# A change to a kernel

A Trainium2 kernel in Tile. Each change is traced through the code before it is run; then its result is given, and at the end why.

## The inputs

From the reference program:

~~~python
kernel_name = 'mk_cond_seq_d4_seqx_r4_8acaa7'
~~~

The reference program's inputs, by name, type and shape:

~~~text
x: float32 [16, 256, 256]
itok_B_0_15: int32 [16]
itok_B_34_63: int32 [16]
fside_Bx16xSxS_0: float32 [16, 16, 256, 256]
itok_B_0_2: int32 [16]
condB_dt: float32 [16]
mask_Bx1xSxS_bk0: bool [16, 1, 256, 256]
L0_cond_down_W: float32 [64, 256]
L0_cond_down_b: float32 [64]
L0_cond_up_W: float32 [256, 64]
L0_cond_up_b: float32 [256]
L0_cond_expert_W: float32 [16, 64, 64]
L0_cond_expert_b: float32 [16, 64]
L0_cond_domain_emb: float32 [16, 64]
L0_cond_ln_gamma: float32 [256]
L0_cond_ln_beta: float32 [256]
L1_cond_W_ada: float32 [256, 512]
L1_cond_b_ada: float32 [512]
L1_cond_Wq: float32 [256, 256]
L1_cond_bq: float32 [256]
L1_cond_Wk: float32 [256, 256]
L1_cond_bk: float32 [256]
L1_cond_Wv: float32 [256, 256]
L1_cond_bv: float32 [256]
L1_cond_Wo: float32 [256, 256]
L1_cond_bo: float32 [256]
L1_cond_W1: float32 [256, 1024]
L1_cond_b1: float32 [1024]
L1_cond_W2: float32 [1024, 256]
L1_cond_b2: float32 [256]
L1_cond_g2: float32 [256]
L1_cond_beta2: float32 [256]
L2_cond_w1_nr: float32 [256, 256]
L2_cond_b1_nr: float32 [256]
L2_cond_w2_nr: float32 [256, 256]
L2_cond_b2_nr: float32 [256]
L2_cond_w1_tsr: float32 [256, 256]
L2_cond_b1_tsr: float32 [256]
L2_cond_w2_tsr: float32 [256, 256]
L2_cond_b2_tsr: float32 [256]
L2_cond_w1_sr: float32 [256, 512]
L2_cond_b1_sr: float32 [512]
L2_cond_w2_sr: float32 [512, 256]
L2_cond_b2_sr: float32 [256]
L2_cond_w3_sr: float32 [256, 256]
L2_cond_b3_sr: float32 [256]
L2_cond_gamma: float32 [256]
L2_cond_beta: float32 [256]
L3_cond_A_grid: float32 [2, 256, 256]
L3_cond_B_grid: float32 [3, 256, 256]
~~~

## The kernel

This version passes the check below. Parts that the changes do not touch are left out, as marked.

~~~python
import math
from contextlib import ExitStack
import numpy as np
import concourse.bass as bass
import concourse.tile as tile
from concourse import mybir
from concourse._compat import with_exitstack
from concourse.masks import make_identity
F32 = mybir.dt.float32
F32R = mybir.dt.float32r
BF16 = mybir.dt.bfloat16
I32 = mybir.dt.int32
# ... lines 13 to 16 left out
P = 128
B, S, D = 16, 256, 256
NC = S // P
E, A = 16, 64
H, HD = 16, 16
HB = 4
F = 1024
NF = F // P
EPS = 1e-5
# ... lines 26 to 45 left out
def _columns():
    half = D // 2
# ... lines 48 to 59 left out
for _name, _n in (
# ... lines 61 to 70 left out
    ("beta2", NC),
    ("b1_sr", NC),
    ("b2_sr", NC),
    ("b1_branch", 3 * NC),
):
    COLUMN[_name] = (COLUMNS, COLUMNS + _n)
    COLUMNS += _n
SHIFTS = []
# ... lines 79 to 85 stand in the diff
        self.table = None
    def add(self, gen, at, per):
        self.chains.append([gen, (self.after, 1), at, 1.0 / per, None, False])
    def take(self):
        at = min(self.free_at)
        n = self.free_at.index(at)
        self.after = max(self.after, at)
        self.free_at[n] = math.inf
# ... lines 94 to 96 left out
    def use(self, engine, cost, after=0.0):
        end = max(self.clock[engine], self.after, after) + cost
        self.clock[engine] = end
        return end + self.LAG[engine]
    def pe(self, cost, after=0.0):
        self.spent += cost
        return self.use("PE", cost, after)
    def dve(self, cost, after=0.0):
        return self.use("DVE", cost, after)
    def act(self, cost, after=0.0, table=None):
        if table and table != self.table:
            self.table = table
            cost += 1.3
        return self.use("ACT", cost, after)
    def pool(self, cost, after=0.0):
        return self.use("POOL", cost, after)
    def dma(self, cost, after=0.0, queue="SP", issue=0.85):
        issued = self.use(queue, issue, after)
        begin = max(self.clock["DMA"], issued)
        self.clock["DMA"] = begin + cost
        return begin + cost + self.LAG["DMA"]
    def start(self, chain):
        at, n = chain[1]
        return max(at, self.clock["PE"], self.bank(n) if n else 0.0)
    def run(self, shifts=()):
        shifts = list(shifts)
        while self.chains:
            while shifts and shifts[0][0] <= self.clock["PE"]:
                _, name, by = shifts.pop(0)
# ... lines 126 to 130 left out
            now = self.clock["PE"] + 0.05
# ... lines 132 to 136 left out
            self.after, self.spent = max(c[1][0], self.clock["PE"] if not ready else 0.0), 0.0
# ... lines 138 to 148 left out
def chain_kernel(ctx: ExitStack, tc: tile.TileContext, t: dict, out: bass.AP):
# ... lines 150 to 152 left out
    flow = Flow(BANKS)
    const = ctx.enter_context(tc.tile_pool(name="const", bufs=1))
    pp = ctx.enter_context(tc.tile_pool(name="ps", bufs=1, space=PSUM))
    def fixed(name, shape, dtype=F32, pool=const):
        return pool.tile(shape, dtype, name=name, tag=name)
    def load(name, src, shape, dtype=F32, engine=None, pool=const):
        got = fixed(name, shape, dtype, pool)
        (engine or nc.scalar).dma_start(out=got, in_=src)
# ... lines 161 to 166 left out
    def misc(name, shape):
        numbers[name] = n = flow.take()
        return pp.tile(shape, F32, name=name, tag=f"m{n}")
    def free(name, at):
        flow.free_at[numbers.pop(name)] = at
        return at
    SIDES = 3
    xp = ctx.enter_context(tc.tile_pool(name="xp", bufs=2))
    side = ctx.enter_context(tc.tile_pool(name="side", bufs=SIDES))
    vas = [fixed(f"c_va{i}", [P, NC, H // 2, 4, HD]) for i in range(2)]
    for va in vas[::-1]:
        nc.vector.memset(va, 0.0)
    def idle(*columns):
# ... lines 180 to 182 left out
        ps = misc(name, [P, NC * S])
        for n in columns:
            nc.tensor.matmul(ps[:, :n], zeros[:, :P], zeros[:, P : P + n], start=True, stop=True)
        free(name, flow.clock["PE"])
# ... lines 187 to 193 left out
    bq, bk, b1, ln2_g, ln2_b, b1_sr, b2_sr, b_ada = (
        columns(n) for n in ("bq", "bk", "b1", "g2", "beta2", "b1_sr", "b2_sr", "b_ada")
    )
    xs, xts, arrives, freed = {}, {}, {}, {}
    def load_turned(p):
        arrives["t", p] = flow.dma(1.5, freed.get("t", 0.0)) if p else 0.0
        xts[p] = xp.tile([P, 2, NC, S], F32, name=f"xt{p}", tag="xt", bufs=1)
        for i in range(2):
            nc.sync.dma_start(out=xts[p][:, i], in_=t["x_t"][2 * p + i])
    def load_x(b):
        arrives["x", b] = flow.dma(0.8, freed.get(("x", b - 3), 0.0)) if b > 1 else 0.0
        xs[b] = xp.tile([P, NC, D], F32, name=f"x{b}", tag="x", bufs=3)
        nc.sync.dma_start(out=xs[b], in_=t["x"][b])
    load_turned(0)
    load_x(0)
    up = load("up", t["up"], [2 * A, D])
    e_rows = load("e_rows", t["expert_rows"], [E + 2, 2 * A])
    wp = ctx.enter_context(tc.tile_pool(name="wp", bufs=2))
    hp = ctx.enter_context(tc.tile_pool(name="hp", bufs=4))
    w_ada = wp.tile([P, NC, 2 * D], F32, name="w_ada", tag="d_w", bufs=1)
    smalls = hp.tile([P, NC * S], F32, name="smalls", tag="d_ln", bufs=1)
# ... lines 215 to 220 left out
    ident = fixed("ident", [P, P])
# ... lines 222 to 224 left out
    inv_sqrt = fixed("inv_sqrt", [P, NC])
# ... lines 226 to 249 left out
    def load_side(m, after=0.0):
# ... lines 251 to 260 left out
    for i, part in enumerate((64.0, 32.0, 4.0)):
# ... lines 262 to 277 left out
    of = ang.unsqueeze(1).to_broadcast([P, 2, B])
    for part in _two_pi_parts():
        nc.vector.scalar_tensor_tensor(red, turns, -part, of, ALU.mult, ALU.add)
        of = red
# ... lines 282 to 286 left out
        nc.scalar.activation(th, emb, AF.Tanh, scale=0.5)
# ... lines 288 to 293 left out
    for part in (slice(4 * D, 5 * D), slice(0, 4 * D)):
# ... lines 295 to 302 left out
    def load_mask(b):
        m8s[b] = wp.tile([P, NC, S], U8, name=f"m8_{b}", tag="m8", bufs=1)
        nc.sync.dma_start(out=m8s[b], in_=t["mask"][b])
        m8_at[b] = flow.dma(0.3) if b else 0.0
    def spread_mask(b):
        negs[b] = wp.tile([P, NC, S], BF16, name=f"neg{b}", tag="neg", bufs=2)
        nc.gpsimd.tensor_scalar(negs[b], m8s.pop(b), MASKED, None, ALU.mult)
        neg_at[b] = flow.pool(1.6)
# ... lines 311 to 314 left out
    def later(name, src, shape, cost):
        return fixed(name, shape), src, cost
    load_side(1)
    wo = load("wo", chunked(t["Wo"]), [P, NC, D], engine=nc.sync)
    load_side(2)
    WEIGHTS = [
        later("w1", chunked(t["W1"]), [P, NC, F], 2.8),
        later("rows_b", rows(t["rows_b"]), [P, 3 * D + B + 24], 1.2),
        later("w2", chunked(t["W2"]), [P, NF, D], 3.1),
        later("w_sr", chunked(t["w_sr"]), [P, 6, D], 2.4),
        later("grids", chunked(t["grids"]), [P, NC, 7 * S], 4.8),
    ]
    w1, rows_b, w2, w_sr, grids = (got for got, *_ in WEIGHTS)
    b2, ln3_g, ln3_b = (rows_b[:, i * D : (i + 1) * D] for i in range(3))
    dt = rows_b[:, 3 * D : 3 * D + B]
    q_g = fixed("q_g", [P, NC, S])
    w1_sr, w2_sr = w_sr[:, :NC, :], w_sr[:, NC:, :]
    a0_g, p_g, b0_g, b1_g, w_g, g_m, h_m = (grids[:, :, i * S : (i + 1) * S] for i in range(7))
    def take_stats(name, src, after, hurry=False):
        mv = xp.tile([P, NC, 2], F32, name=f"mv{name}", tag="mv", bufs=12)
        for c in range(NC):
            st = xp.tile([P, 6], F32, name=f"st{name}_{c}", tag="st", bufs=4)
            nc.vector.bn_stats(st, src[:, c, :])
            nc.vector.bn_aggr(mv[:, c, :], st)
        at = flow.dve(1.06, after)
        rs = xp.tile([P, NC], F32, name=f"rs{name}", tag="rs", bufs=12)
        if hurry:
            nc.vector.tensor_scalar(rs, mv[:, :, 1], EPS, None, ALU.add)
            at = flow.dve(0.2)
        else:
            nc.gpsimd.tensor_scalar(rs, mv[:, :, 1], EPS, None, ALU.add)
            at = flow.pool(0.3, at)
        nc.gpsimd.tensor_tensor(rs, rs, inv_sqrt, ALU.pow)
        return (mv, rs, name), flow.pool(0.75, at)
    def normalized(dst, src, stat, first=False):
        mv, rs, name = stat
        if first or max(flow.clock["DVE"], flow.clock["POOL"]) <= flow.clock["ACT"] + 0.3:
            for c in range(NC):
                nc.vector.tensor_scalar(
                    dst[:, c, :], src[:, c, :], mv[:, c, 0:1], rs[:, c : c + 1], ALU.subtract, ALU.mult
                )
            return flow.dve(0.65, flow.clock["POOL"])
        nb = xp.tile([P, NC], F32, name=f"nb{name}", tag="nb", bufs=4)
        nc.vector.scalar_tensor_tensor(nb, mv[:, :, 0], -1.0, rs, ALU.mult, ALU.mult)
        at = flow.dve(0.2, flow.clock["POOL"])
        for c in range(NC):
            nc.scalar.activation(
                dst[:, c, :], src[:, c, :], AF.Identity, bias=nb[:, c : c + 1], scale=rs[:, c : c + 1]
            )
        return flow.act(0.97, at)
    def normalized_affine(dst, src, stat, gamma, beta, tmp, hurry=False):
        if hurry:
            mv, rs, _ = stat
            for c in range(NC):
                nc.vector.scalar_tensor_tensor(
                    tmp[:, c, :], src[:, c, :], mv[:, c, 0:1], gamma, ALU.subtract, ALU.mult
                )
                nc.vector.scalar_tensor_tensor(
                    dst[:, c, :], tmp[:, c, :], rs[:, c : c + 1], beta, ALU.mult, ALU.add
                )
            return flow.dve(2.1)
        at = normalized(tmp, src, stat)
        both = [P, NC, D]
        nc.gpsimd.tensor_tensor(tmp, tmp, gamma.unsqueeze(1).to_broadcast(both), ALU.mult)
        nc.gpsimd.tensor_tensor(dst, tmp, beta.unsqueeze(1).to_broadcast(both), ALU.add)
        return flow.pool(2.7, at)
    def transposed(ps, src):
        for k in range(NC):
            for c in range(NC):
                nc.tensor.transpose(
                    ps[:, k, c * P : (c + 1) * P], src[:, c, k * P : (k + 1) * P], ident
                )
        return flow.pe(0.47)
    def taken_up(dst, ps, after):
        if flow.clock["DVE"] + 0.6 <= flow.clock["ACT"] + 0.56:
            nc.vector.tensor_copy(dst, ps)
            return flow.dve(0.6, after)
        nc.scalar.copy(dst, ps)
        return flow.act(0.56, after)
    e_add = fixed("e_add", [2 * A, B // 2])
    ada = fixed("ada", [P, 4, B])
    done = set()
    ready, ys, stats2, lns, hts, stats3, biases = {}, {}, {}, {}, {}, {}, {}
    def expert_bias():
        ps_b = misc("ps_b", [2 * A, B // 2])
# ... lines 400 to 404 left out
        return free("ps_b", flow.dve(0.2, flow.pe(0.5)))
    ps_a = {}
    def condition():
        ps_a[0] = misc("ps_a", [P, 4, B])
# ... lines 409 to 418 left out
    def conditioned():
        nc.vector.tensor_tensor(ada, ps_a.pop(0), b_ada.unsqueeze(2).to_broadcast([P, 4, B]), ALU.add)
        nc.vector.tensor_scalar(ada[:, :2, :], ada[:, :2, :], 1.0, None, ALU.add)
        free("ps_a", flow.dve(0.35))
    def add_mask(m):
        both = [P, HB, NC * S]
        nc.gpsimd.dma_start(
            out=sides[m].rearrange("p (h c) k -> p h (c k)", h=HB),
            in_=negs[m // 4].rearrange("p c k -> p (c k)").unsqueeze(1).to_broadcast(both),
            accum_op=ALU.add,
        )
        return flow.dma(5.2, side_at[m], "POOL", 1.38)
    adapted, summed = {}, {}
    def biased(b):
        x = xs[b]
# ... lines 434 to 439 stand in the diff
            yield arrives.get(("t", p), 0.0)
            parts = [slice(i * A, (i + 1) * A) for i in range(2)]
            w, xt = e_ws.pop(p), xts.pop(p)
            ps_h = misc(f"p_h{p}", [2 * A, S])
            freed["t"] = flow.clock["PE"] + 1.3
            for k in range(NC):
                for i in range(2):
                    nc.tensor.matmul(
                        ps_h[parts[i]], w_down[:, k, :], xt[:, i, k, :], start=k == 0, stop=k == NC - 1
                    )
            h1 = xp.tile([2 * A, S], F32, name=f"a_h1{p}", tag="a_h1", bufs=1)
            nc.scalar.activation(h1, ps_h, AF.Gelu, bias=columns("down_b"))
            at = free(f"p_h{p}", flow.act(0.47, flow.pe(1.0), "gelu"))
            if p == 0:
                nc.scalar.dma_start(out=w_ada, in_=chunked(t["W_ada"]))
                nc.scalar.dma_start(out=w_qkv, in_=chunked(t["W_qkv"]))
# ... lines 456 to 461 stand in the diff
                timestep()
                idle(512)
            ps_e = misc(f"p_e{p}", [2 * A, S])
            for i in range(2):
                nc.tensor.matmul(ps_e[parts[i]], w[parts[i]], h1[parts[i]], start=True, stop=True)
            h2 = xp.tile([2 * A, S], F32, name=f"a_h2{p}", tag="a_h2", bufs=1)
            for part in (slice(0, 2 * A),) if p else parts:
                nc.vector.tensor_scalar(h2[part], ps_e[part], e_add[part, p : p + 1], None, ALU.add)
            at = free(f"p_e{p}", flow.dve(0.4, flow.pe(0.58)))
            if p and 2 * p + 2 < B:
                load_turned(p + 1)
                load_expert(p + 1)
            if p:
# ... lines 475 to 481 stand in the diff
                if True:
                    nc.tensor.matmul(
                        ps_u[i][:, c, :], h2[parts[i], c * P : (c + 1) * P], up[parts[i]], start=True, stop=True
                    )
            at = flow.pe(1.0)
            for b in (2 * p, 2 * p + 1):
                if b == 1:
                    yield lambda: ("normal", 0) in done
                x = xs[b]
                nc.vector.tensor_tensor(x, ps_u[b % 2], x, ALU.add)
                adapted[b] = free(f"p_u{b}", flow.dve(0.7, max(at, summed[b])))
                done.add(("adapt", b))
                yield 0.0, 0
    def prepare():
        for b in range(B):
            yield lambda: ("adapt", b) in done
            x, at = xs.pop(b), adapted.pop(b)
# ... lines 499 to 505 left out
            stat, at = take_stats(f"0_{b}", x, at, b == 0)
# ... lines 507 to 512 left out
            tmp = xp.tile([P, NC, D], F32, name=f"b_tmp{b}", tag="b_tmp", bufs=1)
            at = normalized_affine(x, x, stat, ln0_g, ln0_b, tmp, b == 0)
            yield at, 0
            stat, at = take_stats(f"1_{b}", x, at, b == 0)
            freed["x", b] = at + 1.0
            if b == 0:
                conditioned()
                masked.update((m, 0.0) for m in range(4))
            yield at, 0
            if b > 1:
                yield lambda: ("turned", b - 2) in done
# ... lines 524 to 531 stand in the diff
                choose()
                flow.dve(2.2)
                done.add("chosen")
    stacks, first = {}, []
    def stack(b, m, halves, at):
        if (b, m) > (1, 0):
            yield lambda: ("scores", 4 * (b - 1) + 2 * m + 1) in done
        got = wp.tile([P, 2, 3, S], F32R, name=f"c_st{b}_{m}", tag="c_st")
        for e in range(2):
            for r, to, of in ((0, slice(0, 3), slice(0, 3)), (1, slice(1, 3), slice(1, 3)), (1, 0, 3)):
                nc.sync.dma_start(out=got[r::2, e, to].bitcast(F32), in_=halves[e::2, of].bitcast(F32))
                landed = flow.dma((0.5, 0.35, 0.2)[r + (to == 0)], at)
# ... lines 544 to 546 left out
    def project():
        for b in range(B):
            yield lambda: ("normal", b) in done
            ln, at = lns.pop(b)
# ... lines 551 to 553 left out
            ps_t = misc(f"c_t{b}", [P, NC, S])
            at = transposed(ps_t, ln)
            yield at, 0, True
            done.add(("turned", b))
            x_t = wp.tile([P, NC, S], F32, name=f"c_xt{b}", tag="c_xt", bufs=3)
            for k in range(NC):
                nc.scalar.activation(
                    x_t[:, k, :],
                    ps_t[:, k, :],
                    AF.Identity,
                    bias=ada[:, 2 + k, b : b + 1],
                    scale=ada[:, k, b : b + 1],
                )
            yield free(f"c_t{b}", flow.act(0.9, at))
            def through(w, name):
                ps = misc(f"{name}{b}", [P, NC, S])
                for m in range(NC):
                    for k in range(NC):
                        nc.tensor.matmul(
                            ps[:, m, :],
                            w[:, k, m * P : (m + 1) * P],
                            x_t[:, k, :],
# ... lines 576 to 578 left out
                return ps, flow.pe(1.79)
# ... lines 580 to 583 left out
            if b == 0:
                whole = wp.tile([P, 2, 3, S], F32, name="c_qk", tag="c_st").rearrange("p a n q -> p (a n) q")
                qz, k_t = whole[:, :4].rearrange("p (e m) q -> p e m q", m=NC), whole[:, 4:6]
# ... lines 587 to 590 left out
                for m in range(NC):
                    nc.scalar.activation(
                        qz[:, 1, m, :],
                        ps_q[:, m, :],
                        AF.Identity,
                        bias=bqz[:, m : m + 1],
                        scale=columns("odd"),
                    )
                free(f"c_q{b}", flow.act(0.9, flow.dve(0.91, at)))
# ... lines 600 to 604 left out
                for m in range(NC):
                    nc.scalar.activation(k_t[:, m, :], ps_k[:, m, :], AF.Identity, bias=bk[:, m : m + 1])
                free(f"c_k{b}", flow.act(0.73, at))
                first.extend((qz, k_t))
            else:
                halves = [wp.tile([P, 4, S], F32R, name=f"c_qk{b}_{m}", tag="c_qk") for m in range(NC)]
                for name, w, bias, high, low in (("c_q", wq, bq_s, 0, 3), ("c_k", wk, bk, 1, 2)):
# ... lines 612 to 614 left out
                    for m in range(NC):
                        nc.scalar.activation(
                            halves[m][:, high, :], ps_q[:, m, :], AF.Identity, bias=bias[:, m : m + 1]
# ... lines 618 to 620 left out
                    for m in range(NC):
                        nc.vector.scalar_tensor_tensor(
                            halves[m][:, low, :],
                            ps_q[:, m, :],
                            bias[:, m : m + 1],
                            halves[m][:, high, :].bitcast(F32),
                            ALU.add,
                            ALU.subtract,
                        )
                    at = free(f"{name}{b}", flow.dve(0.9, at))
                    yield 0.0
                for m in range(NC):
                    flow.add(stack(b, m, halves[m], at), -9.0, 1e9)
            va = vas[b % 2]
            sums = wp.tile([P, NC, H], F32, name=f"c_sum{b}", tag="c_sum")
            ready[b] = x_t, va, sums
# ... lines 637 to 640 left out
            ps_v = misc(f"c_v{b}", [P, NC, D])
            for c in range(NC):
                for k in range(NC):
                    nc.tensor.matmul(
                        ps_v[:, c, :],
                        x_t[:, k, c * P : (c + 1) * P],
# ... lines 647 to 659 left out
            at = free(f"c_v{b}", flow.dve(0.67, at))
# ... lines 661 to 676 left out
    def weigh():
        at = 0.0
        for m, (b, half, par) in enumerate(QUADS):
# ... lines 680 to 686 left out
            ps = []
# ... lines 688 to 730 left out
            for i in range(4):
# ... lines 732 to 736 left out
                for c in range(NC):
                    nc.vector.tensor_tensor_reduce(
# ... lines 739 to 741 left out
                        scale=-1.0,
# ... lines 743 to 748 left out
                    nc.scalar.activation(
# ... lines 750 to 752 left out
                        bias=mx[:, c : c + 1],
                        scale=-1.0,
                        accum_out=sums[:, c, h : h + 1],
                    )
                    out_ = flow.act(0.49, at, "exp")
# ... lines 758 to 808 left out
    def divide(b, half):
        x_t, _, sums = ready[b]
# ... lines 811 to 822 left out
        at = free(f"c_r{b}_{half}", flow.act(0.29))
# ... lines 824 to 834 left out
        ps_o = misc(f"c_o{b}", [P, NC, D])
# ... lines 836 to 854 left out
        at = flow.pe(2.22)
# ... lines 856 to 860 left out
        at = free(f"c_o{b}", flow.dve(0.67, at))
        stat, at = take_stats(f"2_{b}", y, at)
# ... lines 863 to 865 left out
    def enter():
        for b in range(B):
            yield lambda: ("finish", b) in done
            stat, at = stats2.pop(b)
            yield at, 0
            y = ys[b]
            ln = hp.tile([P, NC, D], F32, name=f"d_ln{b}", tag="d_ln", bufs=1)
            yield normalized(ln, y, stat)
            if b > 1:
                yield lambda: ("widen", b - 2) in done
            ps_t = misc(f"d_t{b}", [P, NC, S])
            at = transposed(ps_t, ln)
            yield at, 0, True
            h_t = hp.tile([P, NC, S], F32, name=f"d_ht{b}", tag="d_ht", bufs=2)
            for k in range(NC):
                nc.scalar.activation(
                    h_t[:, k, :], ps_t[:, k, :], AF.Identity, bias=ln2_b[:, k : k + 1], scale=ln2_g[:, k : k + 1]
# ... lines 883 to 886 left out
            hts[b] = h_t, free(f"d_t{b}", flow.act(0.9, at))
            done.add(("enter", b))
    def feed():
        for b in range(B):
            yield lambda: ("enter", b) in done
            h_t, at = hts.pop(b)
# ... lines 893 to 895 left out
            for j in range(NF // 2):
                ps_f = misc(f"d_f{b}_{j}", [P, 2, S])
                z = hp.tile([P, 2, S], F32, name=f"d_z{b}_{j}", tag="d_z", bufs=4)
                for i in range(2):
                    f = 2 * j + i
                    for k in range(NC):
                        nc.tensor.matmul(
                            ps_f[:, i, :],
# ... lines 904 to 912 left out
                on_act = flow.clock["DVE"] > flow.clock["ACT"] + 0.5
                for i in range(2):
                    f = 2 * j + i
                    if on_act:
                        nc.scalar.activation(z[:, i, :], ps_f[:, i, :], AF.Identity, bias=b1[:, f : f + 1])
                    else:
                        nc.vector.tensor_scalar(z[:, i, :], ps_f[:, i, :], b1[:, f : f + 1], None, ALU.add)
                at = (flow.act if on_act else flow.dve)(0.75 if on_act else 0.79, at)
                nc.scalar.activation(ps_f, z, AF.Tanh, scale=0.851)
# ... lines 922 to 924 left out
                nc.vector.scalar_tensor_tensor(z, ps_f, 1.0, z, ALU.add, ALU.mult)
                at = free(f"d_f{b}_{j}", flow.dve(0.62, at))
                yield 0.0
            yield at
            for c in range(NC):
                ps_o = misc(f"d_o{b}_{c}", [P, D])
                for half in range(2):
                    for f in range(half * NF // 2, (half + 1) * NF // 2):
                        nc.tensor.matmul(
                            ps_o,
# ... lines 935 to 941 left out
                nc.vector.scalar_tensor_tensor(y[:, c, :], ps_o, 0.5, y[:, c, :], ALU.mult, ALU.add)
                at = free(f"d_o{b}_{c}", flow.dve(0.34, max(at, biases[b])))
# ... lines 944 to 947 left out
    ones = fixed("ones", [1, P])
    nc.gpsimd.memset(ones, 1.0)
    chosen = {}
    def choose():
        c_row, c_idx = steer("c", tok[:, 2 * B :], 3)
        is_sr = fixed("is_sr", [P, B])
        nc.vector.tensor_scalar(is_sr, c_row, 3.0, None, ALU.is_equal)
        b1_sel = fixed("b1_sel", [P, B, NC])
        is_c = fixed("is_c", [P, 2, B])
# ... lines 957 to 971 left out
    branch = {}
    def load_branch(b, after=0.0):
        ci = nc.sync.value_load(chosen["idx"][0:1, b : b + 1], min_val=0, max_val=4)
        w = wp.tile([P, NC, 2 * D], F32, name=f"d_w{b}", tag="d_w", bufs=1)
# ... lines 976 to 978 left out
        b_out = wp.tile([P, D], F32, name=f"d_bout{b}", tag="d_bout", bufs=1)
        nc.sync.dma_start(
            out=b_out, in_=t["bl_branch"][bass.ds(ci, 1)].rearrange("e n -> (e n)").partition_broadcast(P)
        )
        flow.dma(1.4, after)
        branch[b] = w[:, :, :D], w[:, :, D:], b_out, flow.dma(0.4, after)
    def end():
        def wide(name):
            return hp.tile([P, NC, S], F32, name=name, tag="h", bufs=3)
        for b in range(B):
            yield lambda: ("feed", b) in done
            b1_sel = chosen["b1"]
            y, at = ys.pop(b)
            named = nc.values_load(chosen["idx"][0:1, b : b + 1])
            yield at
            w_in, w_out, b_out, at_w = branch.pop(b)
            ps_t = misc(f"d_t2{b}", [P, NC, S])
# ... lines 996 to 1016 stand in the diff
                            stop=k == NC - 1,
                        )
# ... lines 1019 to 1025 stand in the diff
            at = flow.act(0.75, 0.0, "gelu")
            with tc.If(named == 3):
                hidden(1, w1_sr)
                bent(1)
# ... lines 1030 to 1063 stand in the diff
                load_branch(b + 1, at_w)
            stats3[b] = y, stat, at
            done.add(("branch", b))
# ... lines 1067 to 1073 stand in the diff
                nc.tensor.matmul(ps[:, :n], ident, w_g[:, 0, :n], start=True, stop=True)
            free("awake", flow.clock["PE"])
        def ends(g):
            return g.rearrange("p c (e j) -> p c e j", j=4)[:, :, 0 : S // 4 : S // 4 - 1, :]
        def outer(g):
            return g[:, :, 0 : S : S - 1]
        edge = [P, NC, 2, 4]
        mid, left, right = (slice(i, i + S - 2) for i in (1, 0, 2))
        yield lambda: ("finish", 0) in done
        edge_r, edge_z, edge_t = (fixed(f"edge_{n}", edge) for n in "rzt")
        for dst, grid, i in ((edge_r, p_g, 0), (edge_t, b1_g, 1), (edge_z, w_g, 2)):
            of = rows_b[:, 3 * D + B + 8 * i : 3 * D + B + 8 * i + 8].rearrange("p (e j) -> p e j", j=4)
            nc.gpsimd.tensor_tensor(dst, ends(grid), of.unsqueeze(1).to_broadcast(edge), ALU.mult)
        nc.gpsimd.tensor_tensor(edge_r, edge_r, edge_t, ALU.add)
        nc.gpsimd.tensor_scalar(a0_g, a0_g, -1.0, None, ALU.mult)
        for e, j in ((0, 0), (1, 3)):
            for dst, grid in ((edge_z, a0_g), (edge_r, b1_g)):
                nc.gpsimd.tensor_tensor(dst[:, :, e, j], dst[:, :, e, j], grid[:, :, e * (S - 1)], ALU.add)
        no_dt = fixed("no_dt", [P, B])
# ... lines 1093 to 1095 left out
        nc.gpsimd.tensor_tensor(q_g, b1_g, p_g, ALU.add)
        nc.gpsimd.tensor_tensor(p_g, b1_g, p_g, ALU.subtract)
        flow.pool(2.5)
        yield 0.0, 0
        for g in (p_g, q_g, w_g):
# ... lines 1101 to 1103 left out
        def edges(engine, name, b, f, table, dst):
            prod = hp.tile(edge, F32, name=f"e_{name}e{b}", tag=f"e_{name}e", bufs=1)
            half = hp.tile([P, NC, 2, 2], F32, name=f"e_{name}h{b}", tag=f"e_{name}h", bufs=1)
            engine.tensor_tensor(prod, ends(f), table, ALU.mult)
            engine.tensor_tensor(half, prod[:, :, :, 0:2], prod[:, :, :, 2:4], ALU.add)
            engine.tensor_tensor(outer(dst), half[:, :, :, 0], half[:, :, :, 1], ALU.add)
        def growth(grow, b):
            nc.scalar.activation(grow, b1_g, AF.Identity, bias=1.0, scale=no_dt[:, b : b + 1])
            return grow, flow.act(0.65)
        def along(ps, w, src, start=False, stop=False):
            for c in range(NC):
                rng = slice(c * P, (c + 1) * P)
                nc.tensor.matmul(
                    ps[:, c, :], w[:, c, rng], src[:, c, :], start=start and c == 0, stop=stop and c == NC - 1
                )
        def across(ps, w, src):
            for c in range(NC):
                near, far = slice(0, 32), slice(P - 32, P)
# ... lines 1122 to 1150 stand in the diff
                across(ps, w_, src)
            along(ps, g_m, a0, stop=True)
            return flow.pe(2.93)
        for b in range(B - 2):
            yield lambda: ("branch", b) in done
            y, stat, at = stats3.pop(b)
            yield at, 0
            at = normalized_affine(y, y, stat, ln3_g, ln3_b, wide(f"e_tmp{b}"))
            yield at, 0
            a0, b0, p, q = (wide(f"e_{n}{b}") for n in ("a0", "b0", "p", "q"))
            grow, at_g = growth(wide(f"e_grow{b}"), b)
            w, o = (wide(f"e_{n}{b}") for n in ("w", "o"))
            nc.gpsimd.tensor_tensor(w, y, w_g, ALU.mult)
            nc.gpsimd.tensor_tensor(a0, y, a0_g, ALU.mult)
            flow.pool(2.54, at)
            yield 0.0, 0
            nc.gpsimd.tensor_tensor(a0[:, :, mid], a0[:, :, mid], w[:, :, right], ALU.add)
            nc.gpsimd.tensor_tensor(a0[:, :, mid], a0[:, :, mid], w[:, :, left], ALU.subtract)
            edges(nc.gpsimd, "z", b, y, edge_z, a0)
            flow.pool(3.35)
            yield 0.0, 0
            nc.gpsimd.tensor_tensor(b0, y, b0_g, ALU.mult)
            at_b = flow.pool(1.27)
            yield 0.0, 0
            nc.gpsimd.tensor_tensor(p, y, p_g, ALU.mult)
            nc.gpsimd.tensor_tensor(q, y, q_g, ALU.mult)
            flow.pool(2.54)
            yield 0.0, 0
            nc.gpsimd.tensor_tensor(w[:, :, mid], p[:, :, right], q[:, :, left], ALU.add)
            edges(nc.gpsimd, "r", b, y, edge_r, w)
            flow.pool(1.97)
            yield at_g, 0
            nc.gpsimd.tensor_tensor(o, y, grow, ALU.mult)
            at_r = flow.pool(1.27, at_g)
            yield at_b
# ... lines 1186 to 1192 stand in the diff
        y, stat, at = stats3.pop(b)
        yield at, 2
        tmp, a0, b0, p, q = (wide(f"e_{x}{b}") for x in ("tmp", "a0", "b0", "p", "q"))
        grow, at_g = growth(wide(f"e_grow{b}"), b)
        w, o = (wide(f"e_{x}{b}") for x in ("w", "o"))
        f, ps_w = (misc(f"{x}{b}", [P, NC, S]) for x in ("e_f", "e_pw"))
        at_f = normalized_affine(f, y, stat, ln3_g, ln3_b, tmp, True)
# ... lines 1200 to 1247 stand in the diff
    flow.add(step(), 4.65, 7.0)
    flow.run(SHIFTS)
def _arrays(inputs):
    v = {k: np.asarray(a) for k, a in inputs.items()}
    l0, l1, l2, l3 = (
        {k[len(p) :]: a for k, a in v.items() if k.startswith(p)} for p in (f"L{i}_cond_" for i in range(4))
    )
    def cols(a):
# ... lines 1256 to 1262 left out
    of = _head_columns()
    for n in ("b_ada", "b1", "g2", "beta2"):
        put(n, cols(l1[n]))
    for n in ("bq", "bk"):
        put(n, cols(l1[n][of]))
    put("b1_sr", cols(l2["b1_sr"][D:]))
    put("b2_sr", cols(l2["b2_sr"]))
    put("b1_branch", np.concatenate([cols(a) for a in (l2["b1_nr"], l2["b1_tsr"], l2["b1_sr"][:D])], 1))
    c[:, COLUMN["down_b"][0]] = np.concatenate([l0["down_b"]] * 2)
    eye = np.eye(A, dtype=np.float32)[None]
    none = np.zeros((D, D), np.float32)
# ... lines 1274 to 1276 left out
    arrays = {
        "tokens": np.concatenate([v["itok_B_0_15"], v["itok_B_34_63"], v["itok_B_0_2"]]),
        "x": v["x"].reshape(B, NC, P, D).transpose(0, 2, 1, 3),
        "x_t": v["x"].transpose(0, 2, 1).reshape(B, NC, P, S).transpose(0, 2, 1, 3),
# ... lines 1281 to 1289 left out
        "expert_rows": np.concatenate(
            [np.pad(l0["expert_b"], ((1, 1), (0, 0))), np.pad(l0["domain_emb"], ((1, 1), (0, 0)), "edge")], 1
# ... lines 1292 to 1295 left out
        "W_qkv": np.concatenate([l1["Wq"][:, of], l1["Wk"][:, of], l1["Wv"]], 1),
        "W_branch": np.stack(
            [
                np.concatenate(w, 1)
                for w in (
# ... lines 1301 to 1303 left out
                    (l2["w1_sr"][:, :D], l2["w3_sr"]),
# ... lines 1305 to 1309 left out
        "w_sr": np.concatenate([l2["w1_sr"][:, D:], l2["w2_sr"]]),
# ... lines 1311 to 1313 left out
def kernel(**inputs):
# ... lines 1315 to 1322 left out
    out = nc.dram_tensor("out", (B, S, D), F32, kind="ExternalOutput").ap()
# ... lines 1324 to 1327 left out
~~~

## The check

Each version is built for the chip and then run in the instruction-level simulator with its race detector on. The run must end, and the outputs must be finite and agree with the reference within bounds. A version can fail by a data race, a semaphore race, a deadlock, NaN or inf, wrong values, a read of memory that it has not written, or a refusal by the build. The simulator fills memory that was never written with NaN and refuses most reads of bytes that still belong to an earlier tile. Tile gives a tile its slot at its first write; tiles of one tag take their slots in the order in which the code first writes them, while other ready work may be reordered; a deadlock over slots is found when the kernel is built.

## Change 1, to the kernel above

~~~diff
--- before.py
+++ after.py
@@ -79,7 +79,7 @@
 class Flow:
     LAG = {"PE": 0.28, "DVE": 0.15, "ACT": 0.15, "POOL": 0.15, "SP": 0.0, "DMA": 3.0}
     def __init__(self, banks):
-        self.clock = dict.fromkeys(self.LAG, 4.2) | {"SP": 17.0, "DMA": 23.0}
+        self.clock = dict.fromkeys(self.LAG, 4.2) | {"SP": 15.0, "DMA": 21.0}
         self.chains = []
         self.after = self.spent = 0.0
         self.free_at = [0.0] * banks
@@ -434,6 +434,11 @@
         nc.gpsimd.tensor_tensor(x, x, up_b.unsqueeze(1).to_broadcast([P, NC, D]), ALU.add)
         summed[b] = flow.pool(1.35, arrives["x", b])
         done.add(("x", b))
+    def lift():
+        for b in range(2, B):
+            yield lambda: b in xs
+            yield arrives["x", b], 0, True
+            biased(b)
     def adapt():
         for p in range(B // 2):
             yield lambda: p in e_ws and (p == 0 or ("normal", 1) in done)
@@ -456,6 +461,7 @@
                 expert_bias()
             if p == 0:
                 biased(0)
+                spread_mask(0)
                 biased(1)
             yield at
             if p == 0:
@@ -475,7 +481,6 @@
                 yield lambda: ("x", 2 * p + 1) in done
             yield at, 2
             if p == 0:
-                spread_mask(0)
                 idle(512)
             ps_u = [misc(f"p_u{2 * p + i}", [P, NC, D]) for i in range(2)]
             for c, i in ((c, i) for i in range(2) for c in range(NC)) if p == 0 else ((c, i) for c in range(NC) for i in range(2)):
@@ -524,8 +529,6 @@
             ln = xp.tile([P, NC, D], F32, name=f"c_ln{b}", tag="c_ln", bufs=2)
             lns[b] = ln, normalized(ln, x, stat, b == 0)
             flow.spent += 1.5
-            for n in (b + 2,) if b + 2 < B else ():
-                biased(n)
             done.add(("normal", b))
             if b == 1:
                 yield 0.0, 0
@@ -996,21 +999,40 @@
             at = transposed(ps_t, y)
             yield at, 0, True
             x_t = wide(f"d_xt{b}")
-            at = free(f"d_t2{b}", taken_up(x_t, ps_t, at))
+            last = b == B - 1
+            if last:
+                nc.scalar.copy(x_t[:, 0, :], ps_t[:, 0, :])
+                nc.vector.tensor_copy(x_t[:, 1, :], ps_t[:, 1, :])
+                at = free(f"d_t2{b}", max(flow.act(0.42, at), flow.dve(0.4, at)))
+            else:
+                at = free(f"d_t2{b}", taken_up(x_t, ps_t, at))
+            def apart(name):
+                if last:
+                    return [misc(f"{name}{b}_{i}", [P, S]) for i in range(NC)]
+                whole = misc(f"{name}{b}", [P, NC, S])
+                return [whole[:, i, :] for i in range(NC)]
+            def freed_(name, at):
+                for i in range(NC) if last else ("",):
+                    free(f"{name}{b}_{i}" if last else f"{name}{b}", at)
+                return at
+            if last:
+                ps_o = apart("d_y")
+                for ps in ps_o:
+                    nc.tensor.matmul(ps, ones, b_out[0:1, :], start=True, stop=False)
+                flow.pe(0.87)
             yield max(at, at_w)
-            by_row = b == B - 1
             biases[b] = 0.0
-            if not by_row:
+            if not last:
                 for c in range(NC):
                     nc.gpsimd.tensor_tensor(y[:, c, :], y[:, c, :], b_out, ALU.add)
                     biases[b] = flow.pool(0.7, at_w)
             hid = [wide(f"d_hid{b}_{j}") for j in range(2)]
-            ps_f = misc(f"d_g{b}", [P, 2, S])
+            ps_f = apart("d_g")
             def hidden(j, w):
                 for m in range(NC):
                     for k in range(NC):
                         nc.tensor.matmul(
-                            ps_f[:, m, :],
+                            ps_f[m],
                             w[:, k, m * P : (m + 1) * P],
                             x_t[:, k, :],
                             start=k == 0,
@@ -1019,7 +1041,7 @@
             def bent(j):
                 for m in range(NC):
                     bias = b1_sr[:, m : m + 1] if j else b1_sel[:, b, m : m + 1]
-                    nc.scalar.activation(hid[j][:, m, :], ps_f[:, m, :], AF.Gelu, bias=bias)
+                    nc.scalar.activation(hid[j][:, m, :], ps_f[m], AF.Gelu, bias=bias)
             hidden(0, w_in)
             yield flow.pe(1.79), 0, True
             bent(0)
@@ -1030,34 +1052,35 @@
                 for m in range(NC):
                     for k in range(4):
                         nc.tensor.matmul(
-                            ps_f[:, m, :],
+                            ps_f[m],
                             w2_sr[:, k, m * P : (m + 1) * P],
                             hid[k // 2][:, k % 2, :],
                             start=k == 0,
                             stop=k == 3,
                         )
                 for m in range(NC):
-                    nc.scalar.activation(hid[0][:, m, :], ps_f[:, m, :], AF.Gelu, bias=b2_sr[:, m : m + 1])
+                    nc.scalar.activation(hid[0][:, m, :], ps_f[m], AF.Gelu, bias=b2_sr[:, m : m + 1])
             gl = hid[0]
-            at = free(f"d_g{b}", at + 0.1)
-            yield 0.0 if by_row else at
-            ps_o = misc(f"d_y{b}", [P, NC, D])
-            if by_row:
-                for c in range(NC):
-                    nc.tensor.matmul(ps_o[:, c, :], ones, b_out[0:1, :], start=c == 0, stop=False)
-                flow.pe(0.87)
-            for c in range(NC):
-                for k in range(NC):
-                    nc.tensor.matmul(
-                        ps_o[:, c, :],
-                        gl[:, k, c * P : (c + 1) * P],
-                        w_out[:, k, :],
-                        start=k == 0 and not by_row,
-                        stop=k == NC - 1 and (c == NC - 1 or not by_row),
-                    )
-            at_w = flow.pe(1.79, at)
+            at = freed_("d_g", at + 0.1)
+            yield at - 0.5 if last else at
+            if not last:
+                ps_y = misc(f"d_y{b}", [P, NC, D])
+                ps_o = [ps_y[:, c, :] for c in range(NC)]
+            for c, k in ((0, 0), (1, 0), (0, 1), (1, 1)) if last else ((0, 0), (0, 1), (1, 0), (1, 1)):
+                nc.tensor.matmul(
+                    ps_o[c],
+                    gl[:, k, c * P : (c + 1) * P],
+                    w_out[:, k, :],
+                    start=k == 0 and not last,
+                    stop=k == NC - 1,
+                )
+            at_w = flow.pe(1.79, at - 0.5 if last else at)
+            if last:
+                stats3[b] = y, ps_o, at_w
+                done.add(("branch", b))
+                return
             yield at_w, 0, True
-            nc.vector.tensor_tensor(y, ps_o, y, ALU.add)
+            nc.vector.tensor_tensor(y, ps_y, y, ALU.add)
             at = free(f"d_y{b}", flow.dve(0.66, max(at_w, biases[b])))
             stat, at = take_stats(f"3_{b}", y, at)
             if b + 1 < B:
@@ -1067,7 +1090,6 @@
     def step():
         def wide(name):
             return hp.tile([P, NC, S], F32, name=name, tag="g", bufs=8)
-        last = []
         def awake(*columns):
             ps = misc("awake", [P, NC * S])
             for n in columns:
@@ -1122,29 +1144,20 @@
                 at, of = (near, far) if c else (far, near)
                 rng = slice(c * P + at.start, c * P + at.stop)
                 nc.tensor.matmul(ps[at, c, :], w[of, 1 - c, rng], src[of, 1 - c, :], start=False, stop=False)
-        def grown(b, ps, w, o, part, cost, at):
-            ps, out_ = ps[:, part, :], o[:, part, :]
-            nc.vector.tensor_tensor(ps, ps, w[:, part, :], ALU.add)
+        def grown(b, ps, w, out_, at):
+            nc.vector.tensor_tensor(ps, ps, w, ALU.add)
             nc.vector.scalar_tensor_tensor(out_, ps, dt[:, b : b + 1], out_, ALU.mult, ALU.add)
-            at = flow.dve(cost, at)
+            at = flow.dve(1.42, at)
             nc.scalar.activation(out_, out_, AF.Relu)
-            flow.dma(0.4 if cost < 1 else 0.8, flow.act(0.54, at))
-            nc.sync.dma_start(out=out[b].rearrange("(c p) d -> p c d", p=P)[:, part, :], in_=out_)
+            flow.dma(0.8, flow.act(0.54, at))
+            nc.sync.dma_start(out=out[b].rearrange("(c p) d -> p c d", p=P), in_=out_)
             return at
-        both = slice(0, NC)
         def on_pool(b, y, p, q, w, at):
             nc.gpsimd.tensor_tensor(p, y, p_g, ALU.mult)
             nc.gpsimd.tensor_tensor(q, y, q_g, ALU.mult)
             nc.gpsimd.tensor_tensor(w[:, :, mid], p[:, :, right], q[:, :, left], ALU.add)
             edges(nc.gpsimd, "r", b, y, edge_r, w)
             return flow.pool(4.5, at)
-        def on_dve(b, f, ps_w, a0):
-            nc.vector.tensor_tensor(ps_w, f, w_g, ALU.mult)
-            nc.vector.tensor_tensor(a0, f, a0_g, ALU.mult)
-            nc.vector.tensor_tensor(a0[:, :, mid], a0[:, :, mid], ps_w[:, :, right], ALU.add)
-            nc.vector.tensor_tensor(a0[:, :, mid], a0[:, :, mid], ps_w[:, :, left], ALU.subtract)
-            edges(nc.vector, "z", b, f, edge_z, a0)
-            return flow.dve(3.2)
         def whole(ps, a0, b0):
             along(ps, h_m, b0, start=True)
             for w_, src in ((h_m, b0), (g_m, a0)):
@@ -1186,7 +1199,7 @@
             ps_d = misc(f"e_d{b}", [P, NC, S])
             at = whole(ps_d, a0, b0)
             yield max(at, at_r), 0, True
-            free(f"e_d{b}", grown(b, ps_d, w, o, both, 1.42, max(at, at_r)))
+            free(f"e_d{b}", grown(b, ps_d, w, o, max(at, at_r)))
             done.add(("step", b))
         b = B - 2
         yield lambda: ("branch", b) in done
@@ -1200,48 +1213,107 @@
         nc.scalar.copy(y, f)
         at_y = flow.act(0.6, at_f)
         nc.vector.tensor_tensor(b0, f, b0_g, ALU.mult)
-        flow.dve(0.66)
+        at_b = flow.dve(0.66)
         at_w = on_pool(b, y, p, q, w, at_y)
-        yield 0.0, 0
-        at = on_dve(b, f, ps_w, a0)
-        free(f"e_pw{b}", at)
-        yield at_g, 0
+        yield flow.clock["DVE"], 0
+        nc.vector.tensor_tensor(ps_w, f, w_g, ALU.mult)
+        nc.vector.tensor_tensor(a0, f, a0_g, ALU.mult)
+        flow.dve(1.36)
+        yield flow.clock["DVE"], 0
+        nc.vector.tensor_tensor(a0[:, :, mid], a0[:, :, mid], ps_w[:, :, right], ALU.add)
+        nc.vector.tensor_tensor(a0[:, :, mid], a0[:, :, mid], ps_w[:, :, left], ALU.subtract)
+        flow.dve(1.36)
+        yield flow.clock["DVE"], 0
+        edges(nc.vector, "z", b, f, edge_z, a0)
+        at_a = free(f"e_pw{b}", flow.dve(0.65))
+        yield max(at_g, flow.clock["DVE"]), 0
         nc.vector.tensor_tensor(o, f, grow, ALU.mult)
         at_r = max(at_w, free(f"e_f{b}", flow.dve(0.66, at_g)))
-        yield at
-        yield lambda: ("branch", B - 1) in done
+        yield at_b
         ps_d = misc(f"e_d{b}", [P, NC, S])
-        at = whole(ps_d, a0, b0)
+        along(ps_d, h_m, b0, start=True)
+        across(ps_d, h_m, b0)
+        flow.pe(1.5)
+        yield at_a
+        across(ps_d, g_m, a0)
+        along(ps_d, g_m, a0, stop=True)
+        at = max(flow.pe(1.43), at_r)
+        yield at, 0, True
+        free(f"e_d{b}", grown(b, ps_d, w, o, at))
         n = B - 1
-        y, stat, at_y = stats3.pop(n)
-        f, ps_w, ps_l = (misc(f"{x}{n}", [P, NC, S]) for x in ("e_f", "e_pw", "e_d"))
-        tmp, b0_, a0_, p_, q_, w_ = (wide(f"e_{x}{n}") for x in ("tmp", "b0", "a0", "p", "q", "w"))
-        grow, o_ = (hp.tile([P, NC, S], F32, name=f"e_{x}{n}", tag="h", bufs=3) for x in ("grow", "o"))
-        grow, at_g = growth(grow, n)
-        awake(256, 256, 256, 256)
-        at_f = normalized_affine(f, y, stat, ln3_g, ln3_b, tmp, True)
-        nc.scalar.copy(y, f)
-        at_y = flow.act(0.6, at_f)
-        nc.vector.tensor_tensor(b0_, f, b0_g, ALU.mult)
-        along(ps_l, h_m, b0_, start=True)
-        across(ps_l, h_m, b0_)
-        flow.pe(1.5, flow.dve(0.66, at_f))
-        at_w = on_pool(n, y, p_, q_, w_, at_y)
-        at_l = on_dve(n, f, ps_w, a0_)
-        across(ps_l, g_m, a0_)
-        along(ps_l, g_m, a0_, stop=True)
-        at_l = flow.pe(1.4, at_l)
-        grown(b, ps_d, w, o, both, 1.42, max(at, at_r))
-        nc.vector.tensor_tensor(o_, f, grow, ALU.mult)
-        flow.dve(0.66, at_g)
+        of_dt = dt[:, n : n + 1]
+        ident_dt = wide("e_id")[:, 0, :P]
+        nc.scalar.activation(ident_dt, ident, AF.Identity, scale=of_dt)
+        edge_l = fixed("edge_l", edge)
+        nc.scalar.activation(edge_l, edge_z, AF.Identity, scale=of_dt)
+        grow, at_g = growth(hp.tile([P, NC, S], F32, name=f"e_grow{n}", tag="h", bufs=3), n)
+        yield lambda: ("branch", n) in done
+        y, ps_y, at_y = stats3.pop(n)
+        tmp, b0, a0, p, q, w = (wide(f"e_{x}{n}") for x in ("tmp", "b0", "a0", "p", "q", "w"))
+        o = hp.tile([P, NC, S], F32, name=f"e_o{n}", tag="h", bufs=3)
+        f = misc(f"e_f{n}", [P, NC, S])
+        awake(*[256] * 8)
+        mv = xp.tile([P, NC, 2], F32, name="mv_last", tag="mv", bufs=12)
+        rs = xp.tile([P, NC], F32, name="rs_last", tag="rs", bufs=12)
         for c in range(NC):
-            grown(n, ps_l, w_, o_, slice(c, c + 1), 0.85, max(at_l, at_w))
+            nc.vector.tensor_tensor(y[:, c, :], ps_y[c], y[:, c, :], ALU.add)
+            free(f"d_y{n}_{c}", flow.dve(0.37, at_y - 0.45 + 0.45 * c))
+            st = xp.tile([P, 6], F32, name=f"st_last{c}", tag="st", bufs=4)
+            nc.vector.bn_stats(st, y[:, c, :])
+            nc.vector.bn_aggr(mv[:, c, :], st)
+            at = flow.dve(0.61)
+            nc.gpsimd.tensor_scalar(rs[:, c : c + 1], mv[:, c, 1:2], EPS, None, ALU.add)
+            nc.gpsimd.tensor_tensor(rs[:, c : c + 1], rs[:, c : c + 1], inv_sqrt[:, :1], ALU.pow)
+            at = flow.pool(1.05, at)
+        for c in range(NC):
+            nc.vector.scalar_tensor_tensor(tmp[:, c, :], y[:, c, :], mv[:, c, 0:1], ln3_g, ALU.subtract, ALU.mult)
+            nc.vector.scalar_tensor_tensor(f[:, c, :], tmp[:, c, :], rs[:, c : c + 1], ln3_b, ALU.mult, ALU.add)
+        flow.dve(1.95, at - 0.5)
+        field = wide(f"e_y{n}")
+        nc.scalar.copy(field, f)
+        nc.gpsimd.tensor_tensor(p, field, p_g, ALU.mult)
+        nc.gpsimd.tensor_tensor(q, field, q_g, ALU.mult)
+        nc.gpsimd.tensor_tensor(w[:, :, mid], p[:, :, right], q[:, :, left], ALU.add)
+        edges(nc.gpsimd, "r", n, field, edge_r, w)
+        ps_w = misc(f"e_pw{n}", [P, NC, S])
+        ps_l = [misc(f"e_d{n}_{c}", [P, S]) for c in range(NC)]
+        def along_last(m, src, c, start=False, stop=False):
+            nc.tensor.matmul(ps_l[c], m[:, c, c * P : (c + 1) * P], src[:, c, :], start=start, stop=stop)
+        def across_last(m, src, c):
+            near, far = slice(0, 32), slice(P - 32, P)
+            at, of = (near, far) if c else (far, near)
+            rng = slice(c * P + at.start, c * P + at.stop)
+            nc.tensor.matmul(ps_l[c][at, :], m[of, 1 - c, rng], src[of, 1 - c, :], start=False, stop=False)
+        def scaled(dst, grid):
+            nc.vector.scalar_tensor_tensor(dst, f, of_dt, grid, ALU.mult, ALU.mult)
+        scaled(b0, b0_g)
+        for c in range(NC):
+            along_last(h_m, b0, c, start=True)
+        for c in range(NC):
+            across_last(h_m, b0, c)
+        awake(*[256] * 4)
+        scaled(ps_w, w_g)
+        scaled(a0, a0_g)
+        nc.vector.tensor_tensor(a0[:, :, mid], a0[:, :, mid], ps_w[:, :, right], ALU.add)
+        nc.vector.tensor_tensor(a0[:, :, mid], a0[:, :, mid], ps_w[:, :, left], ALU.subtract)
+        edges(nc.vector, "z", n, f, edge_l, a0)
+        nc.vector.tensor_tensor(o, f, grow, ALU.mult)
+        for c in range(NC):
+            across_last(g_m, a0, c)
+            along_last(g_m, a0, c)
+        for c in range(NC):
+            nc.tensor.matmul(ps_l[c], ident_dt, w[:, c, :], start=False, stop=False)
+            nc.tensor.matmul(ps_l[c], ident, o[:, c, :], start=False, stop=True)
+            nc.scalar.activation(p[:, c, :], ps_l[c], AF.Relu)
+            nc.sync.dma_start(out=out[n].rearrange("(c p) d -> p c d", p=P)[:, c, :], in_=p[:, c, :])
+        flow.act(0.9, flow.pe(2.5, flow.dve(5.1)))
     flow.add(adapt(), -3.31, 1.2)
     flow.add(prepare(), -2.34, 2.25)
     flow.add(project(), -0.45, 5.7)
     flow.add(weigh(), 0, 21.2)
     flow.add(attend(), 0.9, 11.3)
     flow.add(mask(), -9.0, 1e9)
+    flow.add(lift(), -9.0, 1e9)
     flow.add(enter(), -0.18, 0.44)
     flow.add(feed(), 2.55, 13.9)
     flow.add(end(), 3.08, 3.95)
~~~

### Trace

1. The hunks in order.
- `Flow.clock`: SP and DMA start values.
- `lift()` added; `biased(b)` for b ≥ 2 leaves `prepare` (tag "x", bufs 3).
- `spread_mask(0)` moves between `biased(0)` and `biased(1)` (tags "m8", "neg").
- `end()`, b = 15: `ps_t` is evacuated in halves by ScalarE and VectorE. "d_y" and "d_g" become two `[P, S]` PSUM tiles each, and the bias matmuls move ahead. The matmul order and flags change, and an early `return` is added.
- `step()`: `last = []` and `on_dve` are removed and `grown` takes whole tiles. b = 14 is finished first. The tail n = 15 is rewritten with new "g", "h", "mv", "rs", "st" tiles and PSUM `ps_l[0..1]`.
- `flow.add(lift(), ...)`.

2. Is x biased after its load and before use? `lift` waits on `b in xs`, set in `load_x(b)` together with the DMA and `arrives["x", b]`. `adapt` waits on `("x", 2 * p + 1) in done` and `lift` runs b upward, so `summed[2p]` exists too. Can `prepare` pop `xs[b]` first? It needs `("adapt", b)`, which follows `("x", b)`. Is x(b+3) written before x(b)'s readers are emitted? Past `load_x(0)`, the call sites of `load_x` are left out. `freed.get(("x", b - 3), 0.0)` suggests a call from `prepare`, which the diff does not touch.

3. `spread_mask(0)` reads `m8s.pop(0)`. The call of `load_mask(0)` is left out. The move stays inside `adapt` at p = 0, and the `if b else 0.0` form marks a prologue load. On GpSimd its neighbours touch x0 and x1, different tiles.

4. Two engines on `ps_t`: `[P, 2, 256]` fp32 is 2048 B, one bank. The Trainium skill, "PSUM — Partial Sum Buffer", says two engines on one bank and quadrant collide, reads included. Both reads are of the same tile, and Tile serializes same-bank pairs of two engines within a tensor. The copies run one after the other.

5. Flags on `ps_o` for b = 15. Each `[P, 256]` tile is padded to its own bank. The bias matmul with `start=True` writes 128 partitions × 256 columns and sets those bits. Order (0,0), (1,0), (0,1), (1,1) has `start` False throughout and stops at k = 1 per tile. The `ps_f` groups and the `If` body use other banks, so no start clears `ps_o`. Sum: b_out plus both k terms, as before. For b < 15 the order and flags reproduce the old loop, and `freed_` frees the name `d_g{b}` that `apart` took.

6. Early return: the skipped block held `y += ps`, `free`, `take_stats` and `load_branch` (guarded by `b + 1 < B`, false at 15). `step` redoes the add and statistics per c, frees `d_y15_0` and `d_y15_1`, and unpacks `y, ps_y, at_y` in the stored order. `rs[:, c:c+1]` is written before the pow reads it. The `last` removed from `step` has no printed reader.

7. Bank count; `BANKS` is left out, and the chip has 8. `end(15)` holds four after freeing `d_t215`, with no yield between. `step(14)` holds `e_f14` and `e_pw14`, frees both, then takes `e_d14`: 4 + 2 = 6 at most. The tail holds 2 (`d_y`) + `e_f15` + `awake`, then `e_f15`, `e_pw15`, two `ps_l` and `awake` = 5. The old tail held `e_d14`, three tiles and `awake`, also 5. Three takes follow one yield in `end(15)`, while feed is finished and only `step` and no other chain competes.

8. Tag "g", 8 slots, by first write. For b = 14: grow, tmp, b0, p, q, w, a0, o, which is 8, all released by `grown(14)`. `e_id` is the ninth and needs one slot. grow14's last reader `o = f * grow` and tmp14's readers are emitted earlier and need no later tile. For the tail: e_id, tmp, field, p, q, w, b0, a0 make exactly 8, and every b = 14 reader precedes them in the code. No write waits on a later instruction.

9. Tag "h", 3 slots, shared with `d_xt`, `d_hid_0`, `d_hid_1`. `e_grow15` is now written before `("branch", 15)` is awaited, and its only reader `o = f * grow` comes after all of `end(15)`. Test the worst order, with grow15 written before `d_xt15`.
- grow15 takes slot A, x_t15 slot B, hid0 slot C.
- hid1 is first written by `bent(1)` inside `tc.If(named == 3)`.
- x_t is read by `hidden(1, w1_sr)` inside that same block, and hid0 is read and rewritten there.
- An `If` is scheduled as one unit, so no slot frees for hid1, giving a deadlock at the build.

The middle orders fail equally: grow15 written at any point before the `If` leaves four tiles live. Safe only if the `If` of b = 15 is emitted before `growth(..., n)`.

10. Which order is emitted? `step(14)` starts after `("branch", 14)` and must pass normalized_affine (2.1 DVE), b0, three DVE stages (1.36, 1.36, 0.65), o, about 2.9 of PE, `at_w` after 4.5 of GpSimd, and `grown` (1.42). That is roughly 9 to 10 model units before `growth`. `end(15)` needs `("feed", 15)`, the branch weight load issued at the end of `end(14)` (1.4 + 0.4 + lag 3.0, about 5), a transpose and `hidden(0)` (1.79), then `bent(0)` and the `If`: about 7 units if feed 15 is already done. The yields at `flow.clock["DVE"]` let other chains in. The chain selection in `Flow.run` is left out, so the order is likely but not shown. If the `If` comes first, grow15 takes a slot that x_t15, hid0 or hid1 has released and o15 takes another.

11. Arithmetic of the tail. Old: relu(o + dt·(ps + w)). New: b0, ps_w, a0 and `edge_l` carry dt, so the PE terms carry dt. `ident_dt` adds dt·w, since w comes from unscaled `field` and `edge_r`, and `ident` adds o. Each `ps_l[c]` starts with `along_last(h_m, ..., start=True)` over the full tile, and `awake` starts in another bank. `across_last` uses the same slices as `across`. `scaled` has one PSUM tensor input, `f`, and `ps_w` is an fp32 output. a0's middle and outer columns are all written. `p[:, c, :]` is overwritten by Relu after GpSimd's read, ordered by Tile, then stored. `ident_dt` is read only over the 128 columns written. `edge_l` adds 64 B per partition.

12. Weighing. No fault is certain. Flags, names and arithmetic close in steps 4 to 6 and 11. The riskiest new access is the early write of `e_grow15` into tag "h". It is safe when `with tc.If(named == 3)` for b = 15 is emitted first, which the cost estimate of step 10 favours, and a build deadlock otherwise. The second risk is reordering from the new clocks and `lift`. The forecast is a pass, with deadlock as the main alternative.

Verdict before the run: it passes the check (chance of passing: 66 in 100).

### Result

The version deadlocked.

~~~text
DeadlockException: Deadlock detected!
Tile d_hid15_1_10959 (needed by I-10968, BassTileConditionalBlock from kernel.py::1049) is waiting for a slot of tag 'h' of pool 'hp' (bufs=3); all of that tag's slots are held by d_hid15_0_10958, d_xt15_10951, e_grow15_10932.
If the tiles on a line above must be live at the same time, raise bufs= for their tag or give some of them another tag.
  line 1396, in kernel: with tile.TileContext(nc) as tc:
~~~

## Trying a fix

Step 9 found it: `d_hid15_1_10959`, needed by the conditional block I-10968, waits on tag 'h' with 3 slots, held by `d_hid15_0_10958`, `d_xt15_10951` and the early `e_grow15_10932`. The early growth needs a slot outside 'h'; tag "g" keeps it early.

~~~diff
--- before.py
+++ after.py
@@ -1247,5 +1247,5 @@
         edge_l = fixed("edge_l", edge)
         nc.scalar.activation(edge_l, edge_z, AF.Identity, scale=of_dt)
-        grow, at_g = growth(hp.tile([P, NC, S], F32, name=f"e_grow{n}", tag="h", bufs=3), n)
+        grow, at_g = growth(wide(f"e_grow{n}"), n)
         yield lambda: ("branch", n) in done
         y, ps_y, at_y = stats3.pop(n)
~~~

Tag "h" then holds only `d_xt15` and the two `d_hid15` tiles until the branch is done; `e_o15` follows them. Tag "g" gets nine tail tiles for eight slots, but the ninth, `a0`, is written after the last read of `tmp`, so a slot falls free without a later instruction. The shape is unchanged, so "g" does not grow. What remains is a fault in the rewritten tail that the deadlock hid; a pass is likelier. Chance of passing: 82 in 100.

The patched version passed the check.

The run confirms that `wide(f"e_grow{n}")` cures the fault: the early `growth` stays, and "h" is left to the branch's tiles until its wait is over. It was not run on a chip. Nothing of the change is undone. The price is a ninth tail tile in "g", so a tail write there may wait for one more release. `e_o15` stays in "h", rightly, being first written behind the wait. `lift` and the rewritten tail were not tested alone.

## Why change 1 failed

The deciding rule, stated under the check, is that a tile takes its slot at its first write and tiles of one tag do so in code order. Before the change, `growth(grow, n)` stood behind `yield lambda: ("branch", B - 1) in done`, so it was first written after the `If`, and the three tiles of `end()` could fill "h" exactly. The cycle is a real shortage of slots: `e_grow15` is released only by its reader behind that `If`, and the `If` needs one slot more than is left.

On a chip. The build stops while the instructions are being ordered, so no program exists and nothing reaches a chip.

The trace in hindsight. Step 9 found the fault exactly. Step 10 then set it aside with "roughly 9 to 10 model units" against "about 7 units if feed 15 is already done". That condition was assumed. The first sum also counts `grown (1.42)`, but no yield stands between `grown` and `growth`, so both are emitted in one turn. `end()` begins each b with `yield lambda: ("feed", b) in done` and two more yields before `wide(f"d_xt{b}")`, while the stages of `step(14)` after `("branch", 14)` are apart only by yields for a time or a free bank. No printed line holds `growth(..., n)` back until that `If`, and the diff shows it crossing the one wait that did. The message's ids put `grow` ahead of even `x_t`, the worst order of step 9. Step 12 let a cost estimate stand as the closing line.

The patched version shows no bank fault, but step 7's account of the yields is false. In `end(15)` the two `d_y` tiles are taken before `yield max(at, at_w)` and the two `d_g` tiles after it, so a yield does stand between, and no single yield there is followed by three takes. The second risk, `lift` and the clocks, stands in the patched version and did not fail there.

To carry over. When a tile's first write moves ahead of a wait in an interleaved emitter and shares a tag with tiles of the awaited chain, count live tiles against `bufs` in the worst emission order, with an `If` block as one unit. If in that order the live tiles exceed `bufs`, no holder can be released before the waiting tile is written, and only a timing estimate excludes the order, that estimate does not carry a forecast of a pass.
